# A change to a kernel

A Trainium2 kernel in raw Bass. Each change is traced through the code before it is run; then its result is given, and at the end why.

## The inputs

From the reference program:

~~~python
kernel_name = 'mk_gnn_resnorm_d2_gnn_r64_92fd05'
~~~

The reference program's inputs, by name, type and shape:

~~~text
x: float32 [100000, 64]
src: int32 [50000]
dst: int32 [50000]
edge_weight: float32 [50000]
L0_gnn_W1: float32 [64, 64]
L0_gnn_W2: float32 [64, 64]
L0_gnn_b1: float32 [1, 64]
L0_gnn_b2: float32 [1, 64]
L1_gnn_W1p: float32 [64, 64]
L1_gnn_b1p: float32 [64]
L1_gnn_W2p: float32 [64, 64]
L1_gnn_b2p: float32 [64]
L1_gnn_W1u: float32 [128, 64]
L1_gnn_b1u: float32 [64]
L1_gnn_W2u: float32 [64, 64]
L1_gnn_b2u: float32 [64]
~~~

## The kernel

This version passes the check below. Parts that the changes do not touch are left out, as marked.

~~~python
import numpy as np
import concourse.bass as bass
from concourse import mybir
from contextlib import ExitStack
F32 = mybir.dt.float32
BF16 = mybir.dt.bfloat16
I32 = mybir.dt.int32
ALU = mybir.AluOpType
ACT = mybir.ActivationFunctionType
AX_X = mybir.AxisListType.X
P = 128
D = 64
WT = 4
WE = WT * P
G = 8
CR = P * G
FW = G * D
GH = G // 2
L2_EPS = 1e-12
LN_EPS = 1e-5
SLOPE = 0.2
# ... lines 22 to 32 stand in the diff
        elif k >= 0:
            self.eng.wait_ge(sem, k + 1)
    def wait_slot(self, sems, k, times, since=0):
        n = (k - since) // self.per + 1
        if self.j is not None:
# ... lines 38 to 50 stand in the diff
        body(Turns(eng, per), k)
def gnn_kernel(nc, x, src, dst, edge_weight, w1a, w2a, b1a, b2a, w1p, b1p, w2p, b2p, w1u, b1u, w2u, b2u, out):
    N = x.shape[0]
    E = src.shape[0]
    EC = E // P
    ER = E - EC * P
    NWIN = 2 * -(-E // (2 * WE))
    TILES = NWIN * WT
    assert TILES > EC
    NCH = -(-N // CR)
    TAIL = N - (NCH - 1) * CR
    TG = next(g for g in range(G, 0, -1) if TAIL % g == 0 and TAIL // g <= P)
    TP = TAIL // TG
    TRASH = N + 1
    AROWS = P * -(-(TRASH + WE) // P)
    EXTRA = next(p for p in range(P, 0, -1) if (AROWS - N) % p == 0)
    ZC = AROWS // P * D
    ZPARTS = next(z for z in range(20, 200) if ZC % z == 0)
    x1 = nc.dram_tensor("x1", (N, D), F32, kind="Internal").ap()
    agg = [nc.dram_tensor(f"agg{n}", (AROWS, D), F32, kind="Internal").ap() for n in range(2)]
    ctx = ExitStack()
    with ctx:
        def sb(name, shape, dt=F32, c=ctx):
            return c.enter_context(nc.sbuf_tensor(name, shape, dt))
        def pb(name, c):
            return c.enter_context(nc.psum_tensor(name, [P, 512], F32))
        def sem(name, c=ctx):
            return c.enter_context(nc.semaphore(name))
        gather_idx = [sb(f"gather_idx{n}", [P, TILES], I32) for n in range(2)]
        scatter_raw = [sb(f"scatter_raw{n}", [P, TILES], I32) for n in range(2)]
# ... lines 81 to 88 stand in the diff
        wz = sb("wz", [P, 3 * D])
        wp1 = sb("wp1", [P, P])
        wp2 = sb("wp2", [P, P])
        wu1 = sb("wu1", [P, D])
        wu2 = sb("wu2", [P, P])
        bp1 = sb("bp1", [P, 1])
        bu1 = sb("bu1", [P, 1])
        NB0, NB1, NB2 = 2 * 3 * D, WT * D, G * D
        NB = NB0 + NB1 + NB2
        brow = sb("brow", [1, NB])
        brest = sb("brest", [1, NB])
        bparts = sb("bparts", [1, 3, NB], BF16)
        bias = sb("bias", [P, NB], BF16)
        bias0, bias1, bias2 = bias[:, 0:NB0], bias[:, NB0:NB0 + NB1], bias[:, NB0 + NB1:NB]
        zeros = sb("zeros", [P, max(ZC // ZPARTS, FW)])
        loaded = sem("loaded")
        prepared = sem("prepared")
        made = sem("made")
# ... lines 107 to 109 left out
        zeroed0 = [sem(f"zeroed0_{s}") for s in range(2)]
# ... lines 111 to 126 left out
        for at, times, b in ((NB0, WT, b2p), (NB0 + NB1, G, b2u)):
            for g in range(times):
                weight_loads.append((brow[0:1, at + g * D:at + (g + 1) * D], b.rearrange("(o f) -> o f", o=1)))
        N_TABLES, N_WEIGHTS = 16 * len(table_loads), 16 * len(weight_loads)
        with nc.Block() as block:
            @block.vector
            def _(dve):
                dve.memset(zeros[:, :], 0.0).then_inc(zeros_made, 1)
                for t, pad in ((gather_idx[0], 0), (gather_idx[1], 0), (scatter_raw[0], N), (scatter_raw[1], N)):
                    dve.memset(t[:, EC:TILES], pad)
                dve.memset(ew[:, EC:TILES], 0.0).then_inc(prepared, 1)
                dve.memset(ones3[:, :], 0.0).then_inc(prepared, 1)
                dve.wait_ge(prepared, 2)
# ... lines 140 to 146 stand in the diff
                    dve.tensor_copy(sw[n][:, :, WT:2 * WT], ew[:, :].rearrange("p (k b) -> p k b", b=WT))
# ... lines 148 to 158 stand in the diff
            def _(sp):
                sp.wait_ge(prepared, 1)
                for to, of in table_loads:
                    sp.dma_start(to, of).then_inc(loaded, 16)
                sp.wait_ge(loaded, N_TABLES)
        def edge_phase(n, table_in, table_out):
            c = ExitStack()
            with c:
                idx = [sb(f"idx{n}_{s}", [P, WT], I32, c) for s in range(2)]
                win = [sb(f"win{n}_{s}", [P, 2 * WT], F32, c) for s in range(2)]
                xg = [sb(f"xg{n}_{s}", [P, WT, D], F32, c) for s in range(2)]
                assert SLOWLY <= AHEAD - 2
                PRE = min(AHEAD + SLOWLY, NWIN - 4) if n == 0 else 0
                if PRE:
# ... lines 173 to 187 stand in the diff
                    nt_s = [sb(f"nt_s{s}", [P, 2, P], F32, c) for s in range(2)]
                    g1 = [sb(f"g1_{s}", [P, 2, P], F32, c) for s in range(2)]
                    g2 = [sb(f"g2_{s}", [P, WT, D], F32, c) for s in range(2)]
                    ffn = [pb(f"ffn{s}", c) for s in range(2)]
                    ffo = [pb(f"ffo{s}", c) for s in range(2)]
# ... lines 193 to 211 stand in the diff
                    mixed = sem("mixed")
                    gelu1 = sem("gelu1")
                    mixed2 = sem("mixed2")
                    gelu2 = sem("gelu2")
                with nc.Block() as block:
                    @block.sync
                    def _(sp):
                        def body(t, k):
                            s = k % 2
                            at = t.at(k, 1)
                            if k >= PRE:
                                at4 = t.at(k, WT)
# ... lines 224 to 230 stand in the diff
                            body(Turns(sp, 2), k)
                        if n == 0:
                            sp.wait_ge(zeros_made, 1)
                            cleared = agg[0].rearrange("(p r) f -> p (r f)", p=P)
                            for z in range(ZPARTS):
                                cut = slice(z * ZC // ZPARTS, (z + 1) * ZC // ZPARTS)
                                if z >= 2:
                                    sp.wait_ge(zeroed0[z % 2], 16 * (z // 2))
                                sp.dma_start(cleared[:, cut], zeros[:, 0:ZC // ZPARTS]).then_inc(zeroed0[z % 2], 16)
                        run_turns(sp, 2, 2, START, (NWIN - START) // 2, NWIN - 1, body, range(START - 2, START),
                                  (((START - PRE) // 2, 16 * WT),))
                        if n == 0:
                            sp.wait_ge(prepared, 3)
                            for to, of in weight_loads:
                                sp.dma_start(to, of).then_inc(weights_in, 16)
                            sp.wait_ge(split_done, 1)
                            for r in range(3):
                                sp.dma_start(bias[r:r + 1, :], bparts[0:1, r, :]).then_inc(weights_in, 16)
                            sp.wait_ge(weights_in, N_WEIGHTS + 48)
                    @block.gpsimd
                    def _(pool):
                        early = [(k, b) for k in range(PRE) for b in range(WT)]
                        def gather_early(tiles):
                            for k, b in tiles:
                                at = k * WT + b
                                pool.indirect_dma_start(
# ... lines 257 to 301 stand in the diff
                            last.then_inc(rows_up, 1)
                        def transpose_neighbours(t, k):
                            s = k % 2
                            t.wait_slot(gathered, k, 16 * WT)
                            t.wait(gelu1, k - 2)
                            for q in range(2):
                                last = pe.transpose(ffn[s][:, q * P:(q + 1) * P],
                                                    xg[s][:, 2 * q:2 * q + 2, :].rearrange("p a f -> p (a f)"), ident[:, :])
                            last.then_inc(turned, 1)
                        def first_product(t, k):
                            s = k % 2
                            t.wait(turned_in, k)
                            pe.matmul(ffn[s][:, 256:512], wp1[:, :], nt_s[s][:, :, :].rearrange("p a f -> p (a f)"),
                                      start=True, stop=True).then_inc(mixed, 1)
                        def second_product(t, k):
                            s = k % 2
                            t.wait(gelu1, k)
                            t.wait(gelu2, k - 2)
                            pe.matmul(ffo[s][:, 0:WT * D], ones3[:, :], bias1, start=True, stop=False)
                            for q in range(2):
                                last = pe.matmul(ffo[s][:, q * P:(q + 1) * P], g1[s][:, q, :], wp2[:, :],
                                                 start=False, stop=(q == 1))
# ... lines 324 to 341 stand in the diff
                            if here and n == 1:
                                transpose_neighbours(t, k)
                            if here:
                                spread_rows(t, k)
                            if here and n == 1:
                                first_product(t, k)
                            if last:
                                add_equal(t, k - 1)
# ... lines 350 to 365 stand in the diff
                            act.activation(nt_s[s][:, :, :].rearrange("p a f -> p (a f)"), ffn[s][:, 0:256],
                                           ACT.Copy).then_inc(turned_in, 1)
                        def first_gelu(t, k):
                            s = k % 2
                            t.wait(mixed, k)
                            act.activation(g1[s][:, :, :].rearrange("p a f -> p (a f)"), ffn[s][:, 256:512],
                                           ACT.Gelu, bias=bp1[:, 0:1]).then_inc(gelu1, 1)
# ... lines 373 to 393 stand in the diff
                                sums_to_sbuf(t, k - 1)
# ... lines 395 to 405 stand in the diff
                            dve.memset(bias[:, :], 0.0).then_inc(prepared, 1)
                        def prepare_weights():
                            dve.wait_ge(weights_in, N_WEIGHTS)
                            dve.tensor_scalar(wz[:, 2 * D:3 * D], wz[:, 2 * D:3 * D], SLOPE, None, ALU.mult)
                            b0 = brow[0:1, 0:NB0].rearrange("o (h k f) -> o h k f", h=2, k=3)
                            step = 0
                            def link(ins):
                                nonlocal step
                                step += 1
                                ins.then_inc(chain, 1)
                                dve.wait_ge(chain, step)
                            link(dve.tensor_tensor(b0[:, :, 2, :], b0[:, :, 0, :], b0[:, :, 1, :], ALU.add))
                            link(dve.tensor_scalar(b0[:, :, 2, :], b0[:, :, 2, :], SLOPE, None, ALU.mult))
                            link(dve.tensor_copy(bparts[0:1, 0, :], brow[0:1, :]))
                            link(dve.tensor_tensor(brest[0:1, :], brow[0:1, :], bparts[0:1, 0, :], ALU.subtract))
# ... lines 421 to 496 stand in the diff
            x_in, table_out = (x, x1) if n == 0 else (x1, out)
            c = ExitStack()
            with c:
                S = 6
                GF = 4
                GA = 5 - 2 * n
                sums_of = agg[n][0:N, :]
                pair = [sb(f"pair{n}_{s}", [P, G, 2, D], F32, c) for s in range(S)]
                xs = [sb(f"xs{n}_{s}", [P, G, D], F32, c)[:, :, :] if n == 0 else pair[s][:, :, 0, :] for s in range(S)]
                y = [sb(f"y{n}_{s}", [P, G, D], F32, c) for s in range(S)]
                small = {q: [sb(f"{q}{n}_{s}", [P, G], F32, c) for s in range(S)]
                         for q in ("ssq", "inv", "mean", "var", "rstd")}
                mhalf = sb(f"mhalf{n}", [P, G], F32, c)
                sq_a, sq_b = (sb(f"sq_{q}{n}", [P, G, D], F32, c) for q in "ab")
                turned_s = [[sb(f"turned_s{n}_{s}_{h}", [P, GH * P], F32, c) for h in range(2)] for s in range(2)]
                turned_p = [pb(f"turned_p{n}_{h}", c) for h in range(2)]
                if n == 0:
                    relu = sb("relu", [P, 2, GH, 2 * D], F32, c)
                    zp = [c.enter_context(nc.psum_tensor(f"zp{h}", [P, GH, 256], F32)) for h in range(2)]
# ... lines 516 to 519 left out
                loads = [sem(f"loads{n}_{s}") for s in range(S)]
                stores = [sem(f"stores{n}_{s}") for s in range(S)]
                mhalf_in = sem(f"mhalf_in{n}")
                passed = sem(f"passed_d{n}")
                two = lambda name: [sem(f"{name}{n}_{h}") for h in range(2)]
                turned = two("turned_d")
# ... lines 526 to 539 left out
                START = S + 1
                TURNS = (NCH - START - 4) // S
                def run_steps(eng, steps, counts, laps):
                    def body(t, k):
                        for what, behind in steps:
                            if t.j is not None or 0 <= k - behind < NCH:
                                what(t, k - behind)
                    run_turns(eng, S, min(b for _, b in steps), START, TURNS, NCH - 1 + max(b for _, b in steps), body,
                              counts, laps)
                def wide(t, first=0):
                    return t[:, first:G].rearrange("p (g o) -> p g o", o=1).to_broadcast([P, G - first, D])
                def flat(t):
                    return t.rearrange("p g f -> p (g f)")
                with nc.Block() as block:
                    @block.sync
                    def _(sp):
                        def rows_of(table, t, k):
                            at = t.at(k, CR)
                            if t.j is None and k == NCH - 1:
                                return table[at:at + TAIL, :].rearrange("(p g) f -> p g f", g=TG), TP, TG
                            return table[bass.ds(at, CR), :].rearrange("(p g) f -> p g f", g=G), P, G
                        def load(t, k):
# ... lines 562 to 566 left out
                            for h in range(2):
                                t.wait(turned[h], k - S)
                            sp.dma_start(xs[s][0:p, 0:g, :], xr).then_inc(loads[s], 16)
                            sp.dma_start(pair[s][0:p, 0:g, 1, :], ar).then_inc(loads[s], 16)
                        def store(t, k):
                            s = k % S
                            to, p, g = rows_of(table_out, t, k)
                            t.wait(normed, k)
                            t.wait(normed_act, k)
                            sp.dma_start(to, y[s][0:p, 0:g, :]).then_inc(stores[s], 16)
                        def clear(t, k):
                            to, p, g = rows_of(agg[1], t, k)
                            sp.dma_start(to, zeros[0:p, 0:g * D].rearrange("p (g f) -> p g f", g=g)).then_inc(zeroed1, 16)
# ... lines 580 to 582 left out
                        run_steps(sp, ((load, -3), (store, 5)) + (((clear, 0),) if n == 0 else ()), range(START - 5, START + S + 3 - S), ())
# ... lines 584 to 588 left out
                    def _(pool):
                        pool.memset(mhalf[:, :], -0.5).then_inc(mhalf_in, 1)
                        pool.wait_ge(mhalf_in, 1)
                        def add(t, k):
                            s = k % S
                            t.wait(scaled, k)
                            pool.tensor_tensor(y[s][:, GF:G, :], y[s][:, GF:G, :], xs[s][:, GF:G, :], ALU.add).then_inc(added, 1)
                        def multiply(t, k):
                            s = k % S
                            t.wait_slot(loads, k, 32)
                            for h in range(2):
                                t.wait(turned[h], k - S)
                            pool.tensor_tensor(pair[s][:, :, 0, :], xs[s], pair[s][:, :, 1, :], ALU.mult
# ... lines 602 to 610 left out
                        if n == 0:
                            run_steps(pool, ((add, 3), (inverse_norm, 2), (multiply, -2), (inverse_deviation, 4)),
                                      range(START - 4, START + 4), ((2, 32), (3, 32)))
                        else:
                            run_steps(pool, ((inverse_norm, 2), (inverse_deviation, 4), (add, 2)),
                                      range(START - 4, START + S - 2), ())
                    @block.tensor
                    def _(pe):
                        def transpose_half(h):
                            def step(t, k):
# ... lines 621 to 626 left out
                                for g in range(GH):
                                    last = pe.transpose(turned_p[h][:, g * P:(g + 1) * P], pair[s][:, h * GH + g, :, :].rearrange("p a f -> p (a f)"),
                                                        ident[:, :])
                                last.then_inc(turned[h], 1)
                            return step
                        def products_half(h):
                            def step(t, k):
                                t.wait(turned_in[h], k)
                                t.wait(half_added[h], k - 1)
                                for g in range(0, GH, 2):
                                    pe.matmul(zp[h][:, g:g + 2, 0:3 * D], ones3[:, :],
                                              bias0.rearrange("p (g f) -> p g f", g=2), start=True, stop=False)
                                    for e in range(2):
                                        last = pe.matmul(zp[h][:, g + e, 0:3 * D],
                                                         turned_s[k % 2][h][:, (g + e) * P:(g + e + 1) * P], wz[:, :],
                                                         start=False, stop=(e == 1))
                                last.then_inc(z_up[h], 1)
# ... lines 644 to 651 left out
                        def outputs(t, k):
# ... lines 653 to 655 left out
                            to = out_p[k % 2][:, :].rearrange("p (h g f) -> p h g f", h=2, g=GH)
                            for g in range(GH):
                                last = pe.matmul(to[:, :, g, :], hid_s[k % 2][:, g * P:(g + 1) * P], wu2[:, :],
                                                 start=False, stop=(g == GH - 1))
                            last.then_inc(out_up, 1)
                        if n == 0:
                            run_steps(pe, ((products_half(0), 0), (transpose_half(1), -2), (transpose_half(0), -1),
                                           (products_half(1), -1)), range(START - 1, START + S + 2), ())
                        else:
                            run_steps(pe, ((hidden_half(0), 0), (transpose_half(0), -1), (transpose_half(1), -2),
                                           (outputs, 0), (hidden_half(1), -1)),
                                      range(START - 2, START + S + 1), ((2, 32), (3, 32)))
                    @block.scalar
                    def _(act):
                        if n == 1:
                            act.activation(hid_s[0][:, 0:1], ident[:, 0:1], ACT.Gelu).then_inc(passed, 1)
                            act.wait_ge(passed, 1)
                        def turned_to_sbuf(h):
                            def step(t, k):
                                t.wait(turned[h], k)
                                t.wait(z_up[h] if n == 0 else hid_up[h], k - 2)
                                act.activation(turned_s[k % 2][h][:, :], turned_p[h][:, :], ACT.Copy).then_inc(turned_in[h], 1)
# ... lines 678 to 704 left out
                        def normalize_rows(t, k):
# ... lines 706 to 708 left out
                            for g in range(GA):
                                last = act.activation(y[s][:, g, :], y[s][:, g, :], ACT.Copy, scale=small["rstd"][s][:, g:g + 1])
                            last.then_inc(normed_act, 1)
                        if n == 0:
                            run_steps(act, ((square, 2), (relus(1), 1), (square_centred, 4), (relus(0), 1),
                                            (turned_to_sbuf(0), 0), (turned_to_sbuf(1), -1), (normalize_rows, 5)),
                                      range(START - 5, START + S + 1), ())
                        else:
                            run_steps(act, ((gelu_hidden, 1), (turned_to_sbuf(0), 0), (square_centred, 4),
                                            (turned_to_sbuf(1), -1), (gelu_out, 1), (square, 1),
                                            (normalize_rows, 5)),
                                      range(START - 5, START + S + 1), ((1, 16),))
                    @block.vector
                    def _(dve):
                        def halves(h):
                            return slice(h * GH, (h + 1) * GH)
                        def first_add(h):
                            def step(t, k):
                                t.wait(relu_in[h], k)
                                t.wait_slot(stores, k - S, 16)
                                dve.tensor_tensor(y[k % S][:, halves(h), :], relu[:, h, :, 0:D], zp[h][:, :, 2 * D:3 * D], ALU.add
                                                  ).then_inc(half_added[h], 1)
                            return step
                        def second_add(t, k):
# ... lines 733 to 735 left out
                            dve.tensor_tensor(whole, whole, relu[:, :, :, D:2 * D], ALU.add).then_inc(y_made, 1)
                        def sum_squares(t, k):
                            t.wait(squared, k)
                            dve.tensor_reduce(small["ssq"][k % S][:, :], sq_a[:, :, :], AX_X, ALU.add).then_inc(ssq_in, 1)
# ... lines 740 to 743 left out
                        def scale(t, k):
                            s = k % S
                            t.wait(inv_ready, k)
                            dve.tensor_tensor(y[s][:, :, :], y[s][:, :, :], wide(small["inv"][s]), ALU.mult).then_inc(scaled, 1)
                        def add_rows(t, k):
                            s = k % S
                            t.wait(scaled, k)
                            dve.tensor_tensor(y[s][:, 0:GF, :], y[s][:, 0:GF, :], xs[s][:, 0:GF, :], ALU.add
                                              ).then_inc(added_dve, 1)
                        def mean(t, k):
# ... lines 754 to 756 left out
                            dve.tensor_reduce(small["mean"][s][:, :], y[s][:, :, :], AX_X, ALU.add).then_inc(mean_in, 1)
                        def centre(t, k):
                            s = k % S
                            t.wait(mean_in, k)
                            dve.scalar_tensor_tensor(out=y[s][:, :, :], in0=wide(small["mean"][s]), scalar=-1.0 / D,
                                                     in1=y[s][:, :, :], op0=ALU.mult, op1=ALU.add).then_inc(centred, 1)
                        def variance(t, k):
                            t.wait(squared2, k)
                            dve.tensor_reduce(small["var"][k % S][:, :], sq_b[:, :, :], AX_X, ALU.add).then_inc(var_in, 1)
                        def guard_variance(t, k):
                            var = small["var"][k % S]
                            t.wait(var_in, k)
                            dve.tensor_scalar(var[:, :], var[:, :], LN_EPS, None, ALU.add).then_inc(var_ready, 1)
                        def normalize(t, k):
                            s = k % S
                            t.wait(rstd_ready, k)
                            dve.tensor_tensor(y[s][:, GA:G, :], y[s][:, GA:G, :], wide(small["rstd"][s], GA), ALU.mult
                                              ).then_inc(normed, 1)
                        if n == 0:
                            run_steps(dve, ((second_add, 1), (scale, 2), (sum_squares, 1), (add_rows, 2), (normalize, 5), (first_add(1), 0),
                                            (guard_squares, 1), (variance, 3), (mean, 2), (guard_variance, 3),
                                            (first_add(0), 0), (centre, 2)),
                                      range(START - 5, START + S), ((1, 16), (2, 16)))
                        else:
                            run_steps(dve, ((centre, 3), (scale, 2), (guard_squares, 1), (normalize, 5), (add_rows, 2), (variance, 3),
                                            (mean, 2), (guard_variance, 3), (sum_squares, 0)),
                                      range(START - 5, START + S), ())
# ... lines 784 to 804 left out
~~~

## The check

Each version is built for the chip and then run in the instruction-level simulator with its race detector on. The run must end, and the outputs must be finite and agree with the reference within bounds. A version can fail by a data race, a semaphore race, a deadlock, NaN or inf, wrong values, a read of memory that it has not written, or a refusal by the build. The simulator fills memory that was never written with NaN and refuses most reads of bytes that still belong to an earlier tile.

## Change 1, to the kernel above

~~~diff
--- before.py
+++ after.py
@@ -22,11 +22,12 @@
 AHEAD = 20
 SLOWLY = 14
 class Turns:
-    def __init__(self, eng, per, j=None, counts=(), laps=()):
+    def __init__(self, eng, per, j=None, counts=(), laps=(), many=()):
         self.eng, self.per, self.j = eng, per, j
         if j is not None:
             self.count = {k: eng.snap(j * per + (k + 1)) for k in counts}
             self.lap = {(n, times): eng.snap(j * times + n * times) for n, times in laps}
+            self.many = {(k, times): eng.snap(j * (per * times) + (k + 1) * times) for k, times in many}
     def wait(self, sem, k):
         if self.j is not None:
             self.eng.wait_ge(sem, self.count[k])
@@ -38,13 +39,18 @@
             self.eng.wait_ge(sems[k % self.per], self.lap[n, times])
         elif n > 0:
             self.eng.wait_ge(sems[k % self.per], n * times)
+    def wait_times(self, sem, k, times):
+        if self.j is not None:
+            self.eng.wait_ge(sem, self.many[k, times])
+        elif k >= 0:
+            self.eng.wait_ge(sem, (k + 1) * times)
     def at(self, k, size):
         return k * size if self.j is None else self.eng.snap(self.j * (self.per * size) + k * size)
-def run_turns(eng, per, first, start, turns, last, body, counts=(), laps=()):
+def run_turns(eng, per, first, start, turns, last, body, counts=(), laps=(), many=()):
     for k in range(first, start):
         body(Turns(eng, per), k)
     with eng.Fori(0, turns) as j:
-        t = Turns(eng, per, j, counts, laps)
+        t = Turns(eng, per, j, counts, laps, many)
         for k in range(start, start + per):
             body(t, k)
     for k in range(start + turns * per, last + 1):
@@ -81,8 +87,7 @@
         ew = sb("ew", [P, TILES])
         sw = [sb(f"sw{n}", [P, NWIN, 2 * WT]) for n in range(2)]
         ident = sb("ident", [P, P])
-        earlier = sb("earlier", [P, P])
-        earlier_b = sb("earlier_b", [P, P], BF16)
+        earlier2 = sb("earlier2", [P, 2 * P])
         trash_i = sb("trash_i", [P, WT], I32)
         trash = sb("trash", [P, WT])
         ones3 = sb("ones3", [P, P], BF16)
@@ -140,7 +145,6 @@
                 dve.memset(ones3[0:3, :], 1.0)
                 dve.wait_ge(made, 4)
                 dve.tensor_copy(trash[:, :], trash_i[:, :])
-                dve.tensor_copy(earlier_b[:, :], earlier[:, :])
                 dve.wait_ge(loaded, N_TABLES)
                 for n in range(2):
                     dve.tensor_copy(sw[n][:, :, 0:WT], scatter_raw[n][:, :].rearrange("p (k b) -> p k b", b=WT))
@@ -148,11 +152,11 @@
             @block.gpsimd
             def _(pool):
                 pool.memset(ident[:, :], 0.0).then_inc(made, 1)
-                pool.memset(earlier[:, :], 1.0).then_inc(made, 1)
+                pool.memset(earlier2[:, :], 1.0).then_inc(made, 1)
                 pool.wait_ge(made, 2)
                 pool.affine_select(out=ident[:, :], in_=ident[:, :], compare_op=ALU.not_equal, fill=1.0, base=0,
                                    pattern=[[-1, P]], channel_multiplier=1)
-                pool.affine_select(out=earlier[:, :], in_=earlier[:, :], compare_op=ALU.is_gt, fill=0.0, base=0,
+                pool.affine_select(out=earlier2[:, P:2 * P], in_=earlier2[:, P:2 * P], compare_op=ALU.is_gt, fill=0.0, base=0,
                                    pattern=[[-1, P]], channel_multiplier=1).then_inc(made, 1)
                 pool.iota(trash_i[:, :], pattern=[[P, WT]], base=TRASH, channel_multiplier=1).then_inc(made, 1)
             @block.sync
@@ -173,15 +177,12 @@
                     xg_pre = sb("xg_pre", [P, PRE, WT, D], F32, c)
                     gathered_pre = [sem(f"gathered_pre{q}") for q in range(-(-PRE // 4))]
                 START = PRE + 2 if PRE else 4
-                m = sb(f"m{n}", [P, WT, D], F32, c)
-                part = [[sb(f"part{n}_{q}_{s}", [P, WT, D + 2], BF16, c) for q in range(3)] for s in range(2)]
-                rows = [sb(f"rows{n}_{s}", [P, WE], F32, c) for s in range(2)]
-                eq = [sb(f"eq{n}_{s}", [P, WT * (WE + P)], BF16, c) for s in range(2)]
+                weigh = [[sb(f"weigh{n}_{s}_{b}", [P, (b % 2 + 1) * P], F32, c) for b in range(WT)] for s in range(2)]
+                seen = [sb(f"seen{n}_{b}", [P, 2 * P], F32, c) for b in range(WT)]
                 ms = [sb(f"ms{n}_{s}", [P, WT, D], F32, c) for s in range(2)]
                 before = [sb(f"before{n}_{s}", [P, WT], F32, c) for s in range(2)]
                 shift = [sb(f"shift{n}_{s}", [P, WT], F32, c) for s in range(2)]
                 sidx = [sb(f"sidx{n}_{s}", [P, WT], I32, c) for s in range(2)]
-                masked = sb(f"masked{n}", [P, WT, P], BF16, c)
                 rowp = [pb(f"rowp{n}_{s}", c) for s in range(2)]
                 sums = [pb(f"sums{n}_{s}", c) for s in range(2)]
                 if n == 1:
@@ -193,19 +194,10 @@
                 idx_in = [sem(f"idx_in{n}_{s}") for s in range(2)]
                 win_in = [sem(f"win_in{n}_{s}") for s in range(2)]
                 gathered = [sem(f"gathered{n}_{s}") for s in range(2)]
-                scattered = [sem(f"scattered{n}_{s}") for s in range(2)]
-                rows_up = sem(f"rows_up{n}")
-                rows_in = sem(f"rows_in{n}")
-                compared = sem(f"compared{n}")
-                counted = sem(f"counted{n}")
-                messaged = sem(f"messaged{n}")
-                summed = sem(f"summed{n}")
-                copied = sem(f"copied{n}")
-                indexed = sem(f"indexed{n}")
-                shifted, masked_in, totalled, gated, multiplied, rest1, part0, part1 = (sem(f"{q}{n}") for q in (
-                    "shifted", "masked_in", "totalled", "gated", "multiplied", "rest1_", "part0_", "part1_"))
+                scattered = [sem(f"scattered{n}_{h}") for h in range(2)]
+                rows_up, weighed, counted, shifted, gated, indexed, summed, copied, passed = (sem(f"{q}{n}") for q in (
+                    "rows_up", "weighed", "counted", "shifted", "gated", "indexed", "summed", "copied", "passed"))
                 preset = sem(f"preset{n}")
-                passed = sem(f"passed{n}")
                 if n == 1:
                     turned = sem("turned")
                     turned_in = sem("turned_in")
@@ -224,7 +216,8 @@
                                 t.wait_slot(gathered, k - 2, 16 * WT, PRE)
                                 sp.dma_start(idx[s][:, :], gather_idx[n][:, bass.ds(at4, WT)]).then_inc(idx_in[s], 16)
                             t.wait(shifted, k - 2)
-                            t.wait(multiplied, k - 2)
+                            t.wait(weighed, k - 2)
+                            t.wait(counted, k - 2)
                             sp.dma_start(win[s][:, :], sw[n][:, bass.ds(at, 1), :].rearrange("p o b -> p (o b)")
                                          ).then_inc(win_in[s], 16)
                         for k in range(2):
@@ -257,45 +250,56 @@
                                     out=xg_pre[:, k, b, :], out_offset=None, in_=table_in[:, :],
                                     in_offset=bass.IndirectOffsetOnAxis(ap=gather_idx[n][:, at:at + 1], axis=0),
                                 ).then_inc(gathered_pre[k // 4], 16)
-                        def body(t, k):
+                        def gather(t, k, h):
                             s = k % 2
                             if k < PRE:
-                                at = AHEAD * WT + (k - 2) * WT // 2
-                                gather_early(early[at:at + WT // 2])
+                                at = AHEAD * WT + (k - 2) * WT // 2 + h * WT // 4
+                                gather_early(early[at:at + WT // 4])
                             if PRE <= k < NWIN or t.j is not None:
-                                t.wait_slot(idx_in, k, 16, PRE)
-                                t.wait(multiplied if n == 0 else turned, k - 2)
-                                pool.sem_inc(passed, 1)
-                                for b in range(WT):
+                                if h == 0:
+                                    t.wait_slot(idx_in, k, 16, PRE)
+                                    t.wait(summed if n == 0 else turned, k - 2)
+                                    pool.sem_inc(passed, 1)
+                                for b in range(2 * h, 2 * h + 2):
                                     pool.indirect_dma_start(
                                         out=xg[s][:, b, :], out_offset=None, in_=table_in[:, :],
                                         in_offset=bass.IndirectOffsetOnAxis(ap=idx[s][:, b:b + 1], axis=0),
                                     ).then_inc(gathered[s], 16)
-                            if k >= 2:
-                                if k == 2 and n == 0 and t.j is None:
-                                    for z in range(2):
-                                        pool.wait_ge(zeroed0[z], 16 * len(range(z, ZPARTS, 2)))
-                                t.wait(copied, k - 2)
-                                t.wait(indexed, k - 2)
-                                t.wait_slot(scattered, k - 3, 16 * WT)
-                                pool.sem_inc(passed, 1)
-                                for b in range(WT):
-                                    pool.indirect_dma_start(
-                                        out=table_out[:, :],
-                                        out_offset=bass.IndirectOffsetOnAxis(ap=sidx[s][:, b:b + 1], axis=0),
-                                        in_=ms[s][:, b, :], in_offset=None, compute_op=ALU.add,
-                                    ).then_inc(scattered[s], 16)
+                        def scatter(t, k, h):
+                            s = k % 2
+                            if h == 0:
+                                t.wait(copied, k)
+                                t.wait(indexed, k)
+                                t.wait_times(scattered[1], k - 1, 32)
+                            else:
+                                t.wait_times(scattered[0], k, 32)
+                            pool.sem_inc(passed, 1)
+                            for b in range(2 * h, 2 * h + 2):
+                                pool.indirect_dma_start(
+                                    out=table_out[:, :],
+                                    out_offset=bass.IndirectOffsetOnAxis(ap=sidx[s][:, b:b + 1], axis=0),
+                                    in_=ms[s][:, b, :], in_offset=None, compute_op=ALU.add,
+                                ).then_inc(scattered[h], 16)
+                        def body(t, k):
+                            if k == 2 and n == 0 and t.j is None:
+                                for z in range(2):
+                                    pool.wait_ge(zeroed0[z], 16 * len(range(z, ZPARTS, 2)))
+                            for h in range(2):
+                                if k >= 2:
+                                    scatter(t, k - 2, h)
+                                gather(t, k, h)
                         gather_early(early[0:AHEAD * WT])
                         run_turns(pool, 2, 2 if PRE else 0, START, (NWIN - START) // 2, NWIN + 1, body,
                                   range(START - 2, START),
-                                  (((START - PRE) // 2 + 1, 16), (START // 2 - 1, 16 * WT), (START // 2, 16 * WT)))
-                        for s in range(2):
-                            pool.wait_ge(scattered[s], 16 * WT * (NWIN // 2))
+                                  (((START - PRE) // 2 + 1, 16),), ((START - 3, 32), (START - 2, 32), (START - 1, 32)))
+                        for h in range(2):
+                            pool.wait_ge(scattered[h], 32 * NWIN)
                     @block.tensor
                     def _(pe):
                         def spread_rows(t, k):
                             t.wait_slot(win_in, k, 16)
-                            t.wait(rows_in, k - 2)
+                            t.wait(weighed, k - 2)
+                            t.wait(counted, k - 2)
                             for b in range(WT):
                                 last = pe.transpose(rowp[k % 2][:, b * P:(b + 1) * P],
                                                     win[k % 2][:, b:b + 1].to_broadcast([P, P]), ident[:, :])
@@ -324,18 +328,22 @@
                             last.then_inc(mixed2, 1)
                         def add_equal(t, k):
                             s = k % 2
-                            t.wait(compared, k)
-                            t.wait(messaged, k)
+                            t.wait(weighed, k)
+                            if n == 1:
+                                t.wait(gelu2, k)
+                                of = g2[s]
+                            elif k < PRE:
+                                pe.wait_ge(gathered_pre[k // 4], 16 * WT * min(4, PRE - k // 4 * 4))
+                                of = xg_pre[:, k, :, :]
+                            else:
+                                t.wait_slot(gathered, k, 16 * WT, PRE)
+                                of = xg[s]
                             t.wait(copied, k - 2)
-                            t.wait(indexed, k - 2)
-                            for a in range(WT):
-                                for b in range(WT):
-                                    same = eq[s][:, b * WE + a * P:b * WE + (a + 1) * P]
-                                    for q in range(3):
-                                        w = D + 1 if b < a and q == 0 else D
-                                        last = pe.matmul(sums[s][:, a * (D + 1):a * (D + 1) + w], same,
-                                                         part[s][q][:, b, 0:w], start=(b == q == 0),
-                                                         stop=(b == WT - 1 and q == 2))
+                            for v in range(0, WT, 2):
+                                to = [sums[s][:, (v + a) * D:(v + a + 1) * D] for a in range(2)]
+                                pe.matmul(to[0], weigh[s][v][:, :], of[:, v, :], start=True, stop=False)
+                                pe.matmul(to[0], weigh[s][v + 1][:, 0:P], of[:, v + 1, :], start=False, stop=True)
+                                last = pe.matmul(to[1], weigh[s][v + 1][:, P:2 * P], of[:, v + 1, :], start=True, stop=True)
                             last.then_inc(summed, 1)
                         def body(t, k):
                             here, last = t.j is not None or k < NWIN, t.j is not None or k > 0
@@ -350,16 +358,13 @@
                             if here and n == 1:
                                 second_product(t, k)
                         run_turns(pe, 2, 0, START, (NWIN - START) // 2, NWIN, body, range(START - 3, START + 2),
-                                  ((START // 2 + 1, 16), (START // 2 + 1, 16 * WT)))
+                                  ((START // 2 + 1, 16), (START // 2 + 1, 16 * WT), ((START - PRE - 1) // 2 + 1, 16 * WT),
+                                   ((START - PRE) // 2 + 1, 16 * WT)))
                     @block.scalar
                     def _(act):
                         if n == 1:
                             act.activation(g1[0][:, 0, 0:1], ident[:, 0:1], ACT.Gelu).then_inc(preset, 1)
                             act.wait_ge(preset, 1)
-                        def rows_to_sbuf(t, k):
-                            t.wait(rows_up, k)
-                            t.wait(compared, k - 2)
-                            act.activation(rows[k % 2][:, :], rowp[k % 2][:, :], ACT.Copy).then_inc(rows_in, 1)
                         def neighbours_to_sbuf(t, k):
                             s = k % 2
                             t.wait(turned, k)
@@ -373,21 +378,19 @@
                         def second_gelu(t, k):
                             s = k % 2
                             t.wait(mixed2, k)
-                            t.wait(multiplied, k - 2)
+                            t.wait(summed, k - 2)
                             act.activation(g2[s][:, :, :].rearrange("p a f -> p (a f)"), ffo[s][:, 0:WT * D],
                                            ACT.Gelu).then_inc(gelu2, 1)
                         def sums_to_sbuf(t, k):
-                            t.wait(totalled, k)
-                            t.wait_slot(scattered, k - 2, 16 * WT)
-                            act.activation(ms[k % 2][:, :, :],
-                                           sums[k % 2][:, 0:WT * (D + 1)].rearrange("p (a f) -> p a f", a=WT)[:, :, 0:D],
+                            t.wait(summed, k)
+                            for h in range(2):
+                                t.wait_times(scattered[h], k - 2, 32)
+                            act.activation(ms[k % 2][:, :, :].rearrange("p a f -> p (a f)"), sums[k % 2][:, 0:WT * D],
                                            ACT.Copy).then_inc(copied, 1)
                         def body(t, k):
                             here, last = t.j is not None or k < NWIN, t.j is not None or k > 0
                             if here and n == 1:
                                 neighbours_to_sbuf(t, k)
-                            if here:
-                                rows_to_sbuf(t, k)
                             if here and n == 1:
                                 first_gelu(t, k)
                             if last:
@@ -395,11 +398,9 @@
                             if here and n == 1:
                                 second_gelu(t, k)
                         run_turns(act, 2, 0, START, (NWIN - START) // 2, NWIN, body, range(START - 3, START + 2),
-                                  ((START // 2 - 1, 16 * WT), (START // 2, 16 * WT)))
+                                  (), ((START - 3, 32), (START - 2, 32)))
                     @block.vector
                     def _(dve):
-                        for s in range(2):
-                            dve.memset(part[s][0][:, :, D:D + 2], 1.0)
                         if n == 0:
                             for t in (wp1, wp2, wu2, wz):
                                 dve.memset(t[:, :], 0.0)
@@ -421,76 +422,53 @@
                             link(dve.tensor_copy(bparts[0:1, 1, :], brest[0:1, :]))
                             link(dve.tensor_tensor(brest[0:1, :], brest[0:1, :], bparts[0:1, 1, :], ALU.subtract))
                             dve.tensor_copy(bparts[0:1, 2, :], brest[0:1, :]).then_inc(split_done, 1)
-                        def compare(t, k):
-                            s = k % 2
-                            t.wait(rows_in, k)
+                        def weigh_equal(t, k):
+                            s = k % 2
+                            t.wait(rows_up, k)
                             t.wait_slot(win_in, k, 16)
                             t.wait(summed, k - 2)
                             for b in range(WT):
-                                last = dve.tensor_scalar(eq[s][:, b * WE:(b + 1) * WE], rows[s][:, :], win[s][:, b:b + 1], None,
-                                                         ALU.is_equal)
-                            last.then_inc(compared, 1)
+                                v = b - b % 2
+                                last = dve.tensor_scalar(weigh[s][b][:, :], rowp[s][:, v * P:(b + 1) * P], win[s][:, b:b + 1],
+                                                         win[s][:, WT + b:WT + b + 1], ALU.is_equal, ALU.mult)
+                            last.then_inc(weighed, 1)
+                        def count_earlier(t, k):
+                            s = k % 2
+                            t.wait(gated, k - 2)
+                            t.wait(counted, k - 1)
+                            for b in range(WT):
+                                v, p = b - b % 2, b % 2
+                                last = dve.scalar_tensor_tensor(
+                                    out=seen[b][:, 0:(p + 1) * P], in0=rowp[s][:, v * P:(b + 1) * P], scalar=win[s][:, b:b + 1],
+                                    in1=earlier2[:, (1 - p) * P:2 * P], op0=ALU.is_equal, op1=ALU.mult,
+                                    accum_out=before[s][:, b:b + 1])
+                            last.then_inc(counted, 1)
+                        def shift_index(t, k):
+                            s = k % 2
                             t.wait(indexed, k - 2)
                             dve.tensor_tensor(shift[s][:, :], win[s][:, 0:WT], trash[:, :], ALU.subtract).then_inc(shifted, 1)
-                            t.wait(compared, k)
-                            t.wait(counted, k - 1)
-                            own = eq[s][:, :].rearrange("p (b e) -> p b e", b=WT)[:, :, 0:P]
-                            lower = earlier_b[:, :].rearrange("p (o e) -> p o e", o=1).to_broadcast([P, WT, P])
-                            dve.tensor_tensor(masked[:, :, :], own, lower, ALU.mult).then_inc(masked_in, 1)
-                            t.wait(masked_in, k)
-                            dve.tensor_reduce(before[s][:, :], masked[:, :, :], AX_X, ALU.add).then_inc(counted, 1)
-                        def message(t, k):
-                            s = k % 2
-                            if n == 0:
-                                if k < PRE:
-                                    dve.wait_ge(gathered_pre[k // 4], 16 * WT * min(4, PRE - k // 4 * 4))
-                                    of = xg_pre[:, k, :, :]
-                                else:
-                                    t.wait_slot(gathered, k, 16 * WT, PRE)
-                                    of = xg[s][:, :, :]
-                            else:
-                                t.wait(gelu2, k)
-                                of = g2[s][:, :, :]
-                            t.wait_slot(win_in, k, 16)
-                            t.wait(messaged, k - 1)
-                            wb = win[s][:, WT:2 * WT].rearrange("p (b o) -> p b o", o=1).to_broadcast([P, WT, D])
-                            dve.tensor_tensor(m[:, :, :], of, wb, ALU.mult).then_inc(multiplied, 1)
-                            cut = [part[s][q][:, :, 0:D] for q in range(3)]
-                            t.wait(multiplied, k)
-                            t.wait(summed, k - 2)
-                            dve.tensor_copy(cut[0], m[:, :, :]).then_inc(part0, 1)
-                            t.wait(part0, k)
-                            dve.tensor_tensor(m[:, :, :], m[:, :, :], cut[0], ALU.subtract).then_inc(rest1, 1)
-                            t.wait(rest1, k)
-                            dve.tensor_copy(cut[1], m[:, :, :]).then_inc(part1, 1)
-                            t.wait(part1, k)
-                            dve.tensor_tensor(cut[2], m[:, :, :], cut[1], ALU.subtract).then_inc(messaged, 1)
-                        def index(t, k):
-                            s = k % 2
-                            t.wait(summed, k)
+                        def gate_index(t, k):
+                            s = k % 2
                             t.wait(counted, k)
-                            got = sums[s][:, 0:WT * (D + 1)].rearrange("p (a f) -> p a f", a=WT)[:, 1:WT, D]
-                            dve.tensor_tensor(before[s][:, 1:WT], before[s][:, 1:WT], got, ALU.add).then_inc(totalled, 1)
-                            t.wait(totalled, k)
                             t.wait(shifted, k)
                             dve.scalar_tensor_tensor(out=shift[s][:, :], in0=before[s][:, :], scalar=0.0, in1=shift[s][:, :],
                                                      op0=ALU.is_equal, op1=ALU.mult).then_inc(gated, 1)
+                        def index(t, k):
+                            s = k % 2
                             t.wait(gated, k)
-                            t.wait_slot(scattered, k - 2, 16 * WT)
+                            for h in range(2):
+                                t.wait_times(scattered[h], k - 2, 32)
                             dve.tensor_tensor(sidx[s][:, :], shift[s][:, :], trash[:, :], ALU.add).then_inc(indexed, 1)
                         def body(t, k):
-                            here, last = t.j is not None or k < NWIN, t.j is not None or k > 0
-                            if here and n == 0:
-                                message(t, k)
-                            if here:
-                                compare(t, k)
-                            if last:
+                            if t.j is not None or k < NWIN:
+                                weigh_equal(t, k)
+                                shift_index(t, k)
+                                count_earlier(t, k)
+                                gate_index(t, k)
+                            if t.j is not None or k > 0:
                                 index(t, k - 1)
-                            if here and n == 1:
-                                message(t, k)
                         run_turns(dve, 2, 0, START, (NWIN - START) // 2, NWIN, body, range(START - 3, START + 2),
-                                  ((START // 2 - 1, 16 * WT), (START // 2, 16 * WT), (START // 2 + 1, 16 * WT),
-                                   (START // 2 + 1, 16), ((START - PRE) // 2 + 1, 16 * WT)))
+                                  ((START // 2 + 1, 16),), ((START - 3, 32), (START - 2, 32)))
                         if n == 0:
                             prepare_weights()
         def dense_phase(n):
~~~

### Trace

**Step 1. The hunks in order.**
- `Turns` and `run_turns` gain `many` and `wait_times`, for totals `(k+1)*times`.
- `earlier` and `earlier_b` become `earlier2` [P, 2P] F32, and its conversion goes.
- `m`, `part`, `rows`, `eq` and `masked` go; `weigh` (per slot and tile) and `seen` (per tile) come.
- `scattered` is indexed by half h. `compared`, `rows_in`, `messaged`, `multiplied`, `totalled` and others go; `weighed` comes.
- SP's `win` reload waits on `shifted`, `weighed` and `counted`.
- Pool splits gather and scatter into halves of two tiles.
- PE: `spread_rows` waits change, and `add_equal` uses three fp32 matmuls per tile pair.
- ACT: `rows_to_sbuf` goes, and the copy of `sums` is 256 columns wide.
- DVE: `weigh_equal`, `shift_index`, `count_earlier`, `gate_index`, `index`.

**Step 2. Is the arithmetic still the same sum?** For v=0, `weigh[0]` is [edge e of tile 0, column i of tile 0], equal times e's weight. `weigh[1]` covers columns of tiles 0 and 1 for the edges of tile 1. `to[0]` adds tile 0 and `weigh[1][:, 0:P]`, so a tile 0 row holds all matches of the pair. `to[1]` holds only tile 1's matches.
The count for p=0 uses `earlier2[:, P:2P]`, which keeps column < partition. For p=1 it uses all 256 columns, the first half being 1.0, so any match in tile 0 makes the count positive. Such an edge goes to trash. An edge without one needs only tile 1's sum, which `to[1]` has. The first occurrence therefore carries the whole pair sum exactly once.

**Step 3. What of duplicates across pairs?** Tiles 0,1 and 2,3 may now name one row. `scatter(...,1)` begins with `t.wait_times(scattered[0], k, 32)`: two DMAs of 16 each, so the full count of half 0. `scatter(...,0)` waits `scattered[1], k-1, 32`. The Trainium skill says accumulating DMAs on the same bytes need the earlier one's completion. That is given between halves and between windows. Inside a half, real rows are unique and trash rows are `TRASH + P*b + p`, unique too, while the pad row N lies below TRASH.

**Step 4. Can `scattered[h]` be met by the wrong increments?** Values: window 0 brings 32 and window 1 brings 64. Window k+1's half 0 is issued after Pool saw `scattered[1]` at 32(k+1), which itself follows `scattered[0]` at that count. Only one half is ever in flight, so 32(k+1) can only mean windows through k. The final waits of `32 * NWIN` match 2·16·NWIN.

**Step 5. Loop keys.** PRE is 34 or NWIN-4, both even, so START is even. If PRE=34, START=36.
- Pool: `scatter(k-2)` for k=36,37 waits `scattered[1]` at keys 33,34 and `scattered[0]` at 34,35. `many` has START-3, -2, -1 = 33,34,35. At j=0 key 33 gives 34·32, and each trip adds 64. Counts 34,35 serve `copied`, `indexed` and `summed`. The `idx_in` lap is (36-34)//2+1=2, and k=37 also gives 2.
- PE: `add_equal(35)` needs lap (1)//2+1=1 and `add_equal(36)` needs 2; both are listed. With PRE=0, START=4, PE's slot waits need only lap 3, again listed. `copied` at 33,34 lies in range(33,38).
- ACT and DVE: k-3 = 33,34, both in `many`. The DVE `win_in` lap is 19 for both turns.
- SP: k-2 = 34,35 for `weighed` and `counted`, inside its range; the `gathered` lap is 1.
The last trips, k=NWIN and NWIN+1, scatter NWIN-2 and NWIN-1 with no gather.

**Step 6. Early gathers.** Formerly two tiles per turn; now `+ h * WT // 4` is 0 or 1 with slices of one. The k=2 turn takes entries 80 and 81, so nothing is skipped. Could PE wait on a group Pool has not issued? Before turn k, 76+2k tiles are issued, at most 136; window k-2's group ends at worst at tile 4k+8, at most 136, which fits for k≤34. At k=35 all 136 are issued.

**Step 7. Buffer reuse.**
- `rowp[s]`: read by DVE twice. `spread_rows` waits `weighed` and `counted` at k-2.
- `win[s]`: PE's read is covered because `weighed` follows `rows_up`; the DVE reads are covered by three waits.
- `weigh[s]`: rewritten after `t.wait(summed, k - 2)`, and PE reads after `weighed` k.
- `seen`: single copy, rewritten after `counted` k-1. `before[s]`: rewritten after `gated` k-2, and read by `gate_index` after `counted` k.
- `shift[s]`: rewritten after `indexed` k-2. The in-place gate follows `shifted`, and `index` follows `gated`.
- `xg[s]` for n=0: PE is now the reader, and Pool waits `summed` k-2. For n=1 the reader is the transpose, with `turned`. `g2[s]`: `second_gelu` waits `summed` k-2.
- `sums[s]`: only ACT reads it, and PE waits `copied` k-2. `ms` and `sidx`: both halves of k-2 are awaited.

**Step 8. Does the new coupling close a cycle?** In n=1, PE's `add_equal(k-1)` waits `gelu2` k-1, which ACT issues at the end of turn k-1 after `mixed2` k-1, a product of PE's prior turn. ACT's `sums_to_sbuf(k-1)` waits scatters of k-3, which need `copied` and `indexed` of k-3, both earlier. DVE's `index(k-1)` likewise. For n=0, the gather of k waits `summed` k-2, which `scatter(k-2)` already needed through `copied`. No edge points forward.

**Step 9. PSUM flags.** `to[0]` opens and closes before `to[1]` has start=True in the same bank. By the Trainium skill that clears bits, not data, so finished sums survive. The pair v=2 opens later. Every group is closed when the next starts, and all 256 columns that ACT copies are written.

**Step 10. Operand legality.** `tensor_scalar` has one PSUM input and two F32 pointer scalars; `scalar_tensor_tensor` has one PSUM and one SBUF input, all at partition 0. Matmul operands are both F32 with N=64. The accumulator output is taken as a sum; the Trainium skill does not spell out its reduction op for this instruction. `earlier2` is filled by memset, awaited by `made` 2, then half is masked; the setup block ends before use. Space: about 19.5 KB per partition leaves and 10 KB comes, so it shrinks. Banks are unchanged.

**Step 11. Weighing.** No failing place emerged. The riskiest new access is the second half's accumulate into rows the first half may have touched, closed by `t.wait_times(scattered[0], k, 32)`. The remaining doubt is `accum_out` and unseen lines. The forecast is a pass.

Verdict before the run: it passes the check (chance of passing: 87 in 100).

### Result

The version passed the check.

## Why change 1 passed

A near version failed with a data race:

~~~text
RaceCondition: Single-core race (core 0)
WRITE(seen0_0) without proper synchronization with prior op WRITE(seen0_0) which is DVE instruction #24, but this WRITE is only synchronized with DVE instructions through #13.
[cut]
~~~

From that version to this one:

~~~diff
--- before.py
+++ after.py
@@ -179,5 +179,5 @@
                 START = PRE + 2 if PRE else 4
                 weigh = [[sb(f"weigh{n}_{s}_{b}", [P, (b % 2 + 1) * P], F32, c) for b in range(WT)] for s in range(2)]
-                seen = [sb(f"seen{n}_{b}", [P, 2 * P], F32, c) for b in range(2)]
+                seen = [sb(f"seen{n}_{b}", [P, 2 * P], F32, c) for b in range(WT)]
                 ms = [sb(f"ms{n}_{s}", [P, WT, D], F32, c) for s in range(2)]
                 before = [sb(f"before{n}_{s}", [P, WT], F32, c) for s in range(2)]
@@ -440,5 +440,5 @@
                                 v, p = b - b % 2, b % 2
                                 last = dve.scalar_tensor_tensor(
-                                    out=seen[p][:, 0:(p + 1) * P], in0=rowp[s][:, v * P:(b + 1) * P], scalar=win[s][:, b:b + 1],
+                                    out=seen[b][:, 0:(p + 1) * P], in0=rowp[s][:, v * P:(b + 1) * P], scalar=win[s][:, b:b + 1],
                                     in1=earlier2[:, (1 - p) * P:2 * P], op0=ALU.is_equal, op1=ALU.mult,
                                     accum_out=before[s][:, b:b + 1])
~~~

Within one `count_earlier` call, four DVE instructions are issued with no wait between them, and only `last.then_inc(counted, 1)` signals. The wait `t.wait(counted, k - 1)` orders this call against the previous one, but not tile b=2 against tile b=0 of the same call. The passing version keeps these apart with `seen = [... for b in range(WT)]` and `out=seen[b][...]`, giving four outputs to four tensors. The accumulator outputs also go to separate columns, `before[s][:, b:b + 1]`.

The near version had two tensors and wrote `seen[p]` with p = b % 2, so b=0 and b=2 both wrote `seen0_0`. The message reports a WRITE of `seen0_0` against a prior WRITE by DVE instruction #24, with synchronization only through #13. The later writer is not numbered; likely #24 is b=0 of a call and the later write is b=2 of the same call.

The deciding rule comes from the message: two DVE writes to the same bytes need a wait or an explicit drain between them, even on one queue. No printed line reads `seen`, so the overlap touches only discarded bytes; its effect on a chip was not run.

The other main risk, a row repeated across tile pairs, is closed by `t.wait_times(scattered[0], k, 32)` and by `scattered[1]` at k-1.

The trace in hindsight. The forecast was right. Steps 3 and 4 decided the scatter order: 2 DMAs of 16 give 32 per half, and only one half is in flight. Step 5's keys 33, 34, 35 and its laps recount correctly, as do step 6's 76+2k and 4k+8.

Step 7 is incomplete on `seen`: it closed reuse between calls with `counted` k-1, but did not ask about the four unsynchronized writes inside one call, which the near version's race turns on. Step 1 had noted `seen` as per tile, without drawing that reason.

The pass settles, for the simulator, step 10's doubt about `accum_out` only as far as the gate needs: `before` is compared with 0.0 alone, so the pass does not show that it is a sum. Step 10's reading of it as a sum rested on a guess.

To carry over. When a loop issues several DVE instructions and only the last one signals, check that their outputs, unused ones included, are disjoint within the call as well as ordered between calls.
